# A change to a kernel

A Trainium2 kernel in raw Bass. Each change is traced through the code before it is run; then its result is given, and at the end why.

## The inputs

From the reference program:

~~~python
kernel_name = 'mk_xattn_ffn_d1_seqx_r4_1186a9'
~~~

The reference program's inputs, by name, type and shape:

~~~text
x: float32 [8, 256, 256]
ctx_1024: float32 [8, 77, 256]
mask_BxSxS2_ik1: int32 [8, 256, 77]
L0_xattn_gamma: float32 [256]
L0_xattn_beta: float32 [256]
L0_ffn_w_gate: float32 [256, 8]
L0_ffn_w_gate_up: float32 [8, 256, 2048]
L0_ffn_w_down: float32 [8, 1024, 256]
~~~

## The kernel

This version passes the check below. Parts that the changes do not touch are left out, as marked.

~~~python
from contextlib import ExitStack
import concourse.bass as bass
from concourse import mybir
F32 = mybir.dt.float32
F32R = mybir.dt.float32r
BF16 = mybir.dt.bfloat16
F16 = mybir.dt.float16
I32 = mybir.dt.int32
ALU = mybir.AluOpType
ACT = mybir.ActivationFunctionType
X = mybir.AxisListType.X
P = 128
OFF = -1e36
LOWEST = -3e38
TINY = 1.2e-38
EPS = 1e-5
def block_count(tokens, experts):
    return (2 * tokens - experts) // P + experts
def build(nc, x, ctx, mask, gamma, beta, w_gate, w_gate_up, w_down, out):
    B, S, D = x.shape
    T = ctx.shape[1]
    E, _, F2 = w_gate_up.shape
    F = F2 // 2
    KD = D // P
    TOK = B * S
    NT = TOK // P
    TPB = S // P
    NBLK = block_count(TOK, E)
    HALF = F // 2
    CH = HALF // P
    TE = T + E
    PIECE = 4 * D
    PIECES = (KD * F2 + F // P * D) // PIECE
    GU = KD * F2 // PIECE
    RAW = 3
    ROW = D + E
    BY_DVE = [10, 11, 15]
    BY_ACT = [t for t in range(NT) if t not in BY_DVE]
    MASKED = -2.0 ** 119
    ROUND = 1.5 * 2.0 ** 30
    QUOTA = 2
    PAIRS = B // 2
    FULL = TOK // P
    REGION = FULL * P
    VAL = D + 1
    EPS_COL = 16.0 * EPS ** 0.5
    CTX_AT = {0: 1, 2: 2, 3: 3}
    GROUPS = [range(0, 6), range(6, 12), range(12, 14), range(14, 16)]
    assert PIECES % RAW == 0 and NBLK % 2 == 1 and HALF == 512 and TPB == 2 and KD == 2 and F == PIECE and D == 2 * P and D == 16 ** 2
    assert E * FULL == P and TOK <= 2048 and NT == 16
    x_t = x.rearrange("b (p j) d -> p b j d", j=TPB)
# ... lines 52 to 54 left out
    rows_d = nc.dram_tensor("rows_d", (TOK + 1 + P, ROW), F32).ap()
    rows_t = rows_d[1:TOK + 1, :].rearrange("(b p j) d -> p b (j d)", b=B, j=TPB)
    with ExitStack() as stack:
        def sb(name, shape, dt=F32):
            return stack.enter_context(nc.sbuf_tensor(name, shape, dt))
        def sem(name):
            return stack.enter_context(nc.semaphore(name))
        ident = sb("ident", [P, P])
        before = sb("before", [P, P], BF16)
# ... lines 64 to 122 left out
        ends = sb("ends", [P, E])
# ... lines 124 to 137 left out
        past, past_x = (spent[:, i * NBLK * (E - 1):(i + 1) * NBLK * (E - 1)].rearrange("p (n e) -> p n e", e=E - 1) for i in range(2))
# ... lines 139 to 142 left out
        began = sb("began", [1, NBLK])
# ... lines 144 to 146 left out
        split_t = sb("split_t", [1, NBLK + 1], I32)
# ... lines 148 to 152 left out
        raw = sb("raw", [P, RAW, 4, D])
        w2 = sb("w2", [P, 2 * PIECES, 4, 2, D], F32R)
        tokT_hi = sb("tokT_hi", [P, 2, KD, P], F32R)
        tokT_lo = sb("tokT_lo", [P, 2, KD, P], F32R)
# ... lines 157 to 169 left out
        def place_sel(t):
            return (place_early if t < NT // 2 else place_late)[:, 2 * t % NT:2 * t % NT + 2, :]
        ban = token_sel[:, NT:2 * NT, :].rearrange("p n c -> p (n c)").bitcast(BF16)[:, 0:NT * T].rearrange("p (n t) -> p n t", t=T)
        bank = [stack.enter_context(nc.psum_tensor(f"bank{i}", [P, 512], F32)) for i in range(8)]
# ... lines 174 to 193 left out
        def over_e(ap, n):
            return ap.unsqueeze(2).to_broadcast([P, n, E])
        def over_t(ap, n):
            return ap.unsqueeze(1).to_broadcast([P, n, E])
        def tiles(b):
            return slice(TPB * b, TPB * (b + 1))
        def span(g):
            return slice(g[0], g[-1] + 1)
# ... lines 202 to 275 left out
        tables = sem("tables")
        expert_places = sem("expert_places")
        tables_set = sem("tables_set")
        top_set = sem("top_set")
        other_set = sem("other_set")
# ... lines 281 to 307 left out
        def arrival(b, s):
            return 8 * (b - s) + 16
        def later(b, n):
            return not isinstance(b, int) or b >= n
        def split_high(eng, c):
            eng.wait_ge(raw_in, 16 * (c + 1))
            eng.activation(w2[:, bass.ds(c % (2 * PIECES), 1), :, 0, :].rearrange("p a g d -> p (a g) d"),
                           raw[:, bass.ds(c % RAW, 1)].rearrange("p a g d -> p (a g) d"), ACT.Copy).then_inc(w_hi, 1)
        def split_low(eng, c):
            eng.wait_ge(w_hi, c + 1)
            piece = w2[:, bass.ds(c % (2 * PIECES), 1)]
            eng.tensor_tensor(piece[:, :, :, 1, :].rearrange("p a g d -> p (a g) d"),
                              raw[:, bass.ds(c % RAW, 1)].rearrange("p a g d -> p (a g) d"),
                              piece[:, :, :, 0, :].rearrange("p a g d -> p (a g) d").bitcast(F32),
                              ALU.subtract).then_inc(w_lo, 1)
        def pieces_due(eng, b):
            lo = eng.value_load(split_t[0:1, bass.ds(b, 1)], min_val=PIECES, max_val=PIECES * E)
            hi = eng.value_load(split_t[0:1, bass.ds(b + 1, 1)], min_val=PIECES, max_val=PIECES * E)
            return lo, hi
        def split_due(eng, pieces, split):
            lo, hi = pieces
            with eng.If(lo < hi):
                with eng.Fori(lo, hi) as c:
                    split(eng, c)
        block = stack.enter_context(nc.Block())
        @block.sync
        def _(sp):
            def load_x(b):
                sp.dma_start(x_sb[:, tiles(b), 0:D], x_t[:, b]).then_inc(x_in[b], 16)
# ... lines 337 to 349 left out
            def load_piece(e, i):
                c = PIECES * e + i
                if later(c, 1):
                    sp.wait_ge(raw_in, 16 * c)
# ... lines 354 to 375 left out
            for b in range(B):
                sp.wait_ge(x1_set, TPB * (b + 1))
                sp.dma_start(rows_t[:, b, :], x_sb[:, tiles(b), :].rearrange("p j d -> p (j d)")).then_inc(rows_out, 16)
                sp.dma_start(out_t[:, b], x_sb[:, tiles(b), 0:D]).then_inc(x1_out, 16)
                if 1 <= b < 1 + PIECES - RAW:
                    load_piece(0, RAW + b - 1)
            with sp.Fori(1, E) as e:
                for i in range(PIECES):
                    load_piece(e, i)
        @block.gpsimd
# ... lines 386 to 397 left out
            def x_rstd(b):
                pool.wait_ge(var1, b + 1)
                pool.tensor_tensor(rstd[:, tiles(b)], var_eps[:, tiles(b)], neg_half[:, 0:TPB], ALU.pow).then_inc(rstd1, 1)
            def scales(b):
                pool.wait_ge(squared, TPB * (b + 1))
                pool.tensor_tensor(att_scale[:, tiles(b)], att_var[:, tiles(b)], neg_half[:, 0:TPB], ALU.pow).then_inc(att_scale_set, 1)
            def values_gamma(b):
                pool.wait_ge(gamma_in, 16)
                pool.wait_ge(vals_set, b + 1)
                pool.tensor_tensor(vals_g[:, b, 0:D], vals[:, b, 1:D + 1], gamma_b[:], ALU.mult).then_inc(vals_g_set, 1)
# ... lines 408 to 450 left out
            def gather(b, at):
                if b >= 2:
                    pool.wait_ge(tokT_ps, b - 1)
                    pool.wait_ge(lead_set, b - 1)
                pool.indirect_dma_start(
                    out=tok[:, b % 2, :], out_offset=None,
                    in_=rows_d, in_offset=bass.IndirectOffsetOnAxis(ap=at, axis=0)).then_inc(tok_in[b % 2], 16)
            def add_beta(b):
                pool.wait_ge(beta_in, 16)
                pool.wait_ge(tok_in[b % 2], arrival(b, b % 2))
                pool.tensor_tensor(tok[:, b % 2, 0:D], tok[:, b % 2, 0:D], beta_b[:], ALU.add).then_inc(tok_beta, 1)
            def row_scale(b):
                pool.wait_ge(row_var_set, b + 1)
                s = b % 2
                pool.tensor_tensor(row_rstd[:, s:s + 1], row_var[:, s:s + 1], neg_half[:, 0:1], ALU.pow).then_inc(row_rstd_set, 1)
            def add(b):
                pool.wait_ge(y_set, b + 1)
                if b > 0:
                    pool.wait_ge(added, 16 * b)
                pool.indirect_dma_start(
                    out=out, out_offset=bass.IndirectOffsetOnAxis(ap=out_i[:, b:b + 1], axis=0),
                    in_=y_sb[:, b % 2, :], in_offset=None, compute_op=ALU.add).then_inc(added, 16)
# ... lines 473 to 503 left out
        def _(dve):
            done = {route: 0, tables: 0, index: 0}
            def after(chain):
                dve.wait_ge(chain, done[chain])
            def step(chain, ins):
                ins.then_inc(chain, 1)
                done[chain] += 1
            def ctx_means(i, b0, b1):
                dve.wait_ge(ctx_in[i], 16)
                dve.tensor_reduce(ctx_sum[:, b0:b1], vals[:, b0:b1, 1:D + 1], X, ALU.add).then_inc(ctx_sum_set, 1)
                dve.wait_ge(ctx_sum_set, i + 1)
                dve.tensor_scalar(ctx_mean[:, b0:b1], ctx_sum[:, b0:b1], -1.0 / D, None, ALU.mult).then_inc(ctx_mean_set, 1)
            def bans(i, b0, b1):
                dve.wait_ge(mask_in[i], 16)
                part = slice(TPB * b0, TPB * b1)
                dve.tensor_scalar(ban[:, part, :], cap[:, part, :].bitcast(I32), 0.0, MASKED, ALU.is_equal, ALU.mult).then_inc(ban_set, 1)
            def x_stats(b):
                dve.wait_ge(x_in[b], 16)
                for t in range(TPB * b, TPB * (b + 1)):
                    dve.bn_stats(stats[:, t, :], x_sb[:, t, 0:D]).then_inc(stats1, 1)
                for t in range(TPB * b, TPB * (b + 1)):
                    dve.wait_ge(stats1, t + 1)
                    dve.bn_aggr(mv[:, t, :], stats[:, t, :]).then_inc(mv1, 1)
                dve.wait_ge(mv1, TPB * (b + 1))
                dve.tensor_scalar(var_eps[:, tiles(b)], mv[:, tiles(b), 1], EPS, None, ALU.add).then_inc(var1, 1)
            def masked_logits(b):
                dve.wait_ge(logit_ps, b + 1)
                dve.tensor_reduce(most[:, tiles(b)], ps_logit[b % 2][:, :, 0:T], X, ALU.max).then_inc(most_set, 1)
                dve.wait_ge(bias_set, 1)
                dve.tensor_tensor(x_gate[:, tiles(b), :], ps_logit[b % 2][:, :, T:TE], over_t(bias_g[:], TPB),
                                  ALU.add).then_inc(x_gate_set, 1)
                dve.wait_ge(most_set, b + 1)
                dve.wait_ge(rstd1, b + 1)
                for t in range(TPB * b, TPB * (b + 1)):
                    dve.tensor_scalar(neg_max[:, t:t + 1], most[:, t:t + 1], rstd[:, t:t + 1], -1.0, ALU.mult, ALU.mult).then_inc(masked, 1)
            def x1(b):
                dve.wait_ge(att_scale_set, b + 1)
                dve.wait_ge(x_gate_set, b + 1)
                for t in range(TPB * b, TPB * (b + 1)):
                    dve.wait_ge(attg_ps, t + 1)
                    dve.scalar_tensor_tensor(out=x_sb[:, t, :], in0=ps_attg[t % 2], scalar=att_scale[:, t:t + 1],
                                             in1=x_sb[:, t, :], op0=ALU.mult, op1=ALU.add).then_inc(x1_set, 1)
# ... lines 546 to 564 left out
                step(route, dve.tensor_reduce(slot[:, part, 1], slot_c[:, part, :], X, ALU.max))
                step(route, dve.tensor_reduce(both[:, part], slot_c[:, part, :], X, ALU.add))
                after(route)
                step(route, dve.tensor_tensor(slot[:, part, 0], both[:, part], slot[:, part, 1], ALU.subtract))
                after(route)
                step(route, dve.tensor_scalar(hi[:, part, :], slot[:, part, :], 0.5 - P / 2, ROUND, ALU.add, ALU.add))
                after(route)
                dve.scalar_tensor_tensor(out=neg_lo[:, part, :], in0=hi[:, part, :], scalar=-ROUND, in1=slot[:, part, :],
                                         op0=ALU.add, op1=ALU.subtract).then_inc(parts_set, 1)
            def select(i, g):
                n, part = len(g), span(g)
                dve.wait_ge(parts_set, i + 1)
                after(route)
                dve.tensor_tensor(token_sel[:, 2 * g[0]:2 * (g[-1] + 1), :].rearrange("p (n c) q -> p n c q", c=2),
                                  count_hi[:].unsqueeze(1).unsqueeze(1).to_broadcast([P, n, 2, P]),
                                  hi[:, part, :].unsqueeze(3).to_broadcast([P, n, 2, P]), ALU.is_equal).then_inc(token_set, 1)
            def places(i, tiles_):
                dve.wait_ge(parts_set, i + 1)
                for t in tiles_:
                    for c in range(2):
                        dve.tensor_scalar(place_sel(t)[:, c, :], neg_count[:], neg_lo[:, t, c:c + 1], number[:, t:t + 1], ALU.is_equal, ALU.mult
                                          ).then_inc(last_place, 1)
            def row_stats(b, s, e):
                own = tok[:, s, bass.ds(D + e, 1)]
                if isinstance(b, int) and b == 0:
                    dve.wait_ge(tok_in[0], 16)
                    dve.wait_ge(beta_in, 16)
                    dve.tensor_tensor(tok[:, 0, 0:D], tok[:, 0, 0:D], beta_b[:], ALU.add).then_inc(tok_beta, 1)
                dve.wait_ge(tok_beta, b + 1)
                dve.bn_stats(row_stat[:, s, :], tok[:, s, 0:D]).then_inc(row_stats_set, 1)
                dve.max(top[:, s, :], tok[:, s, D:ROW]).then_inc(top_set, 1)
                dve.wait_ge(row_stats_set, b + 1)
                if not isinstance(b, int):
                    dve.sem_inc(row_seen, 1)
                dve.bn_aggr(row_mv[:, s, :], row_stat[:, s, :]).then_inc(row_mv_set, 1)
                dve.wait_ge(top_set, b + 1)
                dve.tensor_scalar(other[:, s:s + 1], own, top[:, s, 0:1], top[:, s, 1:2], ALU.subtract, ALU.subtract).then_inc(other_set, 1)
                dve.wait_ge(row_mv_set, b + 1)
                dve.tensor_scalar(tok[:, s, 0:D], tok[:, s, 0:D], row_mv[:, s, 0:1], None, ALU.subtract).then_inc(tok_set, 1)
                if later(b, 2):
                    dve.wait_ge(row_rstd_set, b - 1)
                dve.tensor_scalar(row_var[:, s:s + 1], row_mv[:, s, 1:2], EPS, None, ALU.add).then_inc(row_var_set, 1)
                dve.wait_ge(other_set, b + 1)
                dve.tensor_scalar(lead[:, s:s + 1], own, other[:, s:s + 1], 0.5, ALU.add, ALU.mult).then_inc(lead_set, 1)
            def per_block(ap, n):
                return ap[0:n, 0:E - 1].unsqueeze(1).to_broadcast([n, NBLK, E - 1])
            def block_columns():
                after(tables)
                step(tables, dve.tensor_scalar(jump[:], padded[:], -1.0 / P, float(FULL), ALU.mult, ALU.add))
                step(tables, dve.tensor_tensor(past[:], block_start[:].unsqueeze(2).to_broadcast([P, NBLK, E - 1]), per_block(ends, P), ALU.is_ge))
                after(tables)
                step(tables, dve.tensor_tensor(past_x[:], past[:], per_block(jump, P), ALU.mult))
                after(tables)
                step(tables, dve.tensor_reduce(column[:], past_x[:], X, ALU.add))
                after(tables)
                dve.scalar_tensor_tensor(out=column_sel[:], in0=column[:], scalar=part_no[:], in1=neg_block[:],
                                         op0=ALU.subtract, op1=ALU.is_equal).then_inc(column_sel_set, 1)
            def block_experts():
                step(tables, dve.tensor_reduce(expert_f[:], past[0:1], X, ALU.add))
                after(tables)
                step(tables, dve.tensor_copy(expert_t[:], expert_f[:]))
            ctx_means(0, 0, 2)
            dve.wait_ge(colsum_ps, 1)
            dve.scalar_tensor_tensor(out=wg_sb[:, :, 0, :], in0=ps_colsum.unsqueeze(1).to_broadcast([P, KD, E]), scalar=-1.0 / D,
                                     in1=w_gate_sb[:], op0=ALU.mult, op1=ALU.add).then_inc(centred_set, 1)
            bans(0, 0, 2)
            x_stats(0)
            dve.wait_ge(centred_set, 1)
            dve.wait_ge(cols_ps, 1)
            dve.scalar_tensor_tensor(out=wg_sb[:, :, 1, :], in0=wg_sb[:, :, 0, :], scalar=16.0,
                                     in1=ps_cols[:, 0:KD].unsqueeze(2).to_broadcast([P, KD, E]), op0=ALU.mult, op1=ALU.mult).then_inc(wg_set, 1)
            dve.tensor_tensor(wg_sb[:, :, 2, :], wg_sb[:, :, 0, :], ps_cols[:, KD:2 * KD].unsqueeze(2).to_broadcast([P, KD, E]),
                              ALU.mult).then_inc(wg_set, 1)
            dve.wait_ge(bias_ps, 1)
            dve.tensor_copy(bias_g[:], ps_bias).then_inc(bias_set, 1)
            masked_logits(0)
            x_stats(1)
            ctx_means(1, 2, 4)
            for i in range(B + 1):
                if i + 2 < B:
                    x_stats(i + 2)
                if i == 0:
                    bans(1, 2, B)
                if i == 3:
                    split_low(dve, 0)
                if i == 8:
                    select(1, GROUPS[1])
                    slots(2, GROUPS[2])
                if i + 1 < B:
                    masked_logits(i + 1)
                if i == 0:
                    ctx_means(2, 4, B)
                if i >= 1:
                    x1(i - 1)
                if i == 4:
                    dve.wait_ge(const, 16)
                    choose(GROUPS[0])
                if i == 5:
                    slots(0, GROUPS[0])
                    split_low(dve, 1)
                if i == 6:
                    select(0, GROUPS[0])
                    choose(GROUPS[1])
                if i == 7:
                    slots(1, GROUPS[1])
                    split_low(dve, 2)
                    choose(GROUPS[2])
            choose(GROUPS[3])
            places(1, BY_DVE[:2])
            slots(3, GROUPS[3])
            places(3, BY_DVE[2:])
            select(3, GROUPS[3])
            select(2, GROUPS[2])
            step(tables, dve.tensor_scalar(count_up[:], ps_count, float(P - 1), None, ALU.add))
            after(tables)
            step(tables, dve.tensor_scalar(blocks_i[:], count_up[:], P.bit_length() - 1, None, ALU.arith_shift_right))
            dve.wait_ge(token_ps, len(GROUPS))
            step(index, dve.tensor_scalar(spare_0[:], ps_token[:, 0:1], 0.0, spare_no[:], ALU.is_equal, ALU.mult))
            after(index)
            dve.tensor_tensor(gather_0[:], ps_token[:, 0:1], spare_0[:], ALU.add).then_inc(gather_0_set, 1)
            after(tables)
            step(tables, dve.tensor_scalar(padded[:], blocks_i[:], float(P), float(P), ALU.mult, ALU.max))
            after(tables)
            step(tables, dve.tensor_tensor(cum_part[:], up_to[:], padded[:].unsqueeze(1).to_broadcast([P, E, E]), ALU.mult))
            after(tables)
            step(tables, dve.tensor_reduce(ends[:], cum_part[:], X, ALU.add))
            after(tables)
            block_columns()
            block_experts()
            dve.wait_ge(packed_ps, 1)
            step(index, dve.tensor_scalar(spare_at[:], ps_packed, 0.0, spare_no[:], ALU.is_equal, ALU.mult))
            after(index)
            dve.tensor_tensor(gather_i[:], ps_packed, spare_at[:], ALU.add).then_inc(gather_set, 1)
            step(index, dve.tensor_tensor(row_f[:], ps_packed, spare_at[:], ALU.add))
            after(index)
            dve.tensor_scalar(out_i[:], row_f[:], -1.0, None, ALU.add).then_inc(out_set, 1)
            row_stats(0, 0, 0)
            def tok_low(b, s):
                dve.wait_ge(tokT_hi_set, b + 1)
                dve.tensor_tensor(tokT_lo[:, s], ps_tokT.rearrange("p (k c) -> p k c", k=KD), tokT_hi[:, s].bitcast(F32),
                                  ALU.subtract).then_inc(tokT_lo_set, 1)
            def gate_half(b, s, h):
                dve.wait_ge(gated_set, 2 * b + h + 1)
                if later(b, 1):
                    dve.wait_ge(aT_ps, 2 * b + h - 1)
                dve.scalar_tensor_tensor(out=act[:, h, :], in0=ps_u[h][:, :], scalar=row_rstd[:, s:s + 1], in1=gated[:, h, :],
                                         op0=ALU.mult, op1=ALU.mult).then_inc(act_set, 1)
            def act_low(b, h):
                dve.wait_ge(aT_hi_set, 2 * b + h + 1)
                dve.tensor_tensor(aT_lo[:, h], ps_aT[h][:, :].rearrange("p (k c) -> p k c", k=CH), aT_hi[:, h].bitcast(F32),
                                  ALU.subtract).then_inc(aT_lo_set, 1)
            def weighted(b, s):
                dve.wait_ge(share_beta_set, b + 1)
                dve.wait_ge(down_done, 2 * b + 2)
                if later(b, 1):
                    dve.wait_ge(y_set, b)
                dve.scalar_tensor_tensor(out=y_low[:], in0=ps_y[:, D:2 * D], scalar=share_at[:, s:s + 1], in1=share_beta[:, s, :],
                                         op0=ALU.mult, op1=ALU.add).then_inc(y_low_set, 1)
                if later(b, 2):
                    dve.wait_ge(added, 16 * (b - 1))
                dve.wait_ge(y_low_set, b + 1)
                dve.scalar_tensor_tensor(out=y_sb[:, s, :], in0=ps_y[:, 0:D], scalar=share_at[:, s:s + 1],
                                         in1=y_low[:], op0=ALU.mult, op1=ALU.add).then_inc(y_set, 1)
            def expert_of(b):
                return dve.value_load(expert_t[0:1, bass.ds(b, 1)], min_val=0, max_val=E - 1)
            def experts(b, s, last=False, ahead=True):
                gate_half(b, s, 0)
                act_low(b - 1, 1)
                if not last:
                    tok_low(b + 1, 1 - s)
                    pieces = pieces_due(dve, b)
                gate_half(b, s, 1)
                act_low(b, 0)
                weighted(b - 1, 1 - s)
                if ahead:
                    row_stats(b + 2, s, expert_of(b + 2))
                if not last:
                    split_due(dve, pieces, split_low)
            tok_low(0, 0)
            split_low(dve, 3)
            after(tables)
            step(tables, dve.tensor_scalar(expert_i[:], expert_t[:], 1, None, ALU.bitwise_and))
            step(tables, dve.tensor_scalar(weights_t[:], expert_f[:], float(PIECES), float(PIECES), ALU.mult, ALU.add))
            step(tables, dve.tensor_scalar(early_t[:], expert_f[:, 1:2], float(PIECES), float(GU), ALU.mult, ALU.add))
            after(tables)
            dve.tensor_scalar(place_t[:], expert_i[:], float(PIECES), None, ALU.mult).then_inc(expert_places, 1)
            row_stats(1, 1, expert_of(1))
            gate_half(0, 0, 0)
            tok_low(1, 1)
            split_low(dve, 4)
            step(tables, dve.tensor_tensor(past_x[0:1], past[0:1], per_block(ends, 1), ALU.mult))
            after(tables)
            step(tables, dve.tensor_reduce(began[:], past_x[0:1], X, ALU.max))
            gate_half(0, 0, 1)
            act_low(0, 0)
            after(tables)
            step(tables, dve.tensor_tensor(due[:, 0, :], block_start[0:1, :], began[:], ALU.subtract))
            step(tables, dve.tensor_scalar(due[:, 1, :], expert_f[:], float(PIECES), None, ALU.mult))
            after(tables)
            step(tables, dve.tensor_scalar(due[:, 0, :], due[:, 0, :], QUOTA / P, float(QUOTA + PIECES), ALU.mult, ALU.add))
            step(tables, dve.tensor_scalar(due[:, 2, :], due[:, 1, :], 2.0 * PIECES, float(PIECES * E), ALU.add, ALU.min))
            step(tables, dve.tensor_scalar(due[:, 3, :], due[:, 1, :], float(PIECES), None, ALU.add))
            after(tables)
            step(tables, dve.tensor_tensor(due[:, 0, :], due[:, 0, :], due[:, 1, :], ALU.add))
            after(tables)
            step(tables, dve.tensor_tensor(due[:, 0, 0:NBLK - 1], due[:, 0, 0:NBLK - 1], due[:, 3, 1:NBLK], ALU.max))
            after(tables)
            step(tables, dve.tensor_tensor(split_t[:, 1:NBLK + 1], due[:, 0, :], due[:, 2, :], ALU.min))
            after(tables)
            dve.memset(split_t[:, 0:1], PIECES).then_inc(tables_set, 1)
            split_low(dve, PIECES - 1)
            row_stats(2, 0, expert_of(2))
            split_due(dve, pieces_due(dve, 0), split_low)
            experts(1, 1)
            experts(2, 0)
            with dve.Fori(1, NBLK // 2 - 1) as i:
                experts(2 * i + 1, 1)
                experts(2 * i + 2, 0)
            experts(NBLK - 2, 1, ahead=False)
            experts(NBLK - 1, 0, last=True, ahead=False)
            act_low(NBLK - 1, 1)
            weighted(NBLK - 1, 0)
        @block.scalar
        def _(act_e):
            act_e.dma_start(vals[:, 0:2, 1:D + 1], ctx_t[:, 0:2, :]).then_inc(ctx_in[0], 16)
            act_e.dma_start(w_gate_sb[:], w_gate.rearrange("(k p) e -> p k e", p=P)).then_inc(wg_in, 16)
            act_e.dma_start(cap[:, 0:4, :].rearrange("p (b j) t -> p b (j t)", j=TPB).bitcast(I32), mask_t[:, 0:2, :]).then_inc(mask_in[0], 16)
            act_e.wait_ge(const, 2)
            act_e.activation(exp_ready[:], neg_half[:, 0:1], ACT.Exp)
            def centre(b):
                act_e.wait_ge(ctx_mean_set, min(b // 2, 2) + 1)
                act_e.activation(vals[:, b, 1:D + 1], vals[:, b, 1:D + 1], ACT.Identity, bias=ctx_mean[:, b:b + 1]).then_inc(vals_set, 1)
            def copy_ctxT(g):
                act_e.wait_ge(ctxT_ps, g + 1)
                act_e.activation(ctxT[:, 2 * g:2 * g + 2, :, 0:T], ps_ctxT, ACT.Copy, scale=1.0 / 16).then_inc(ctxT_set, 1)
            def copy_ctxg(g):
                act_e.wait_ge(ctxg_ps, g + 1)
                act_e.activation(vals_g[:, 2 * g:2 * g + 2, D:ROW], ps_ctxg[g], ACT.Copy).then_inc(ctxg_set, 1)
            def copy_xT(b):
                act_e.wait_ge(xT_ps, b + 1)
                if b >= 2:
                    act_e.wait_ge(logit_ps, b - 1)
                act_e.activation(xT[:, b % 2], ps_xT, ACT.Copy).then_inc(xT_set, 1)
            def exps(b):
                act_e.wait_ge(masked, TPB * (b + 1))
                act_e.wait_ge(x_gate_set, b + 1)
                for j in range(TPB):
                    t = TPB * b + j
                    act_e.activation(probs[:, b % 2, j, :], ps_logit[b % 2][:, j, 0:T], ACT.Exp, bias=neg_max[:, t:t + 1],
                                     scale=rstd[:, t:t + 1]).then_inc(probs_set, 1)
            def copy_pT(b):
                act_e.wait_ge(pT_ps, b + 1)
                if b >= 2:
                    act_e.wait_ge(attg_ps, TPB * (b - 1))
                act_e.activation(probsT[:, b % 2], ps_pT[b % 2], ACT.Copy).then_inc(pT_set, 1)
            def square(t):
                act_e.wait_ge(att_ps, t + 1)
                if t >= 2:
                    act_e.wait_ge(squared, t - 1)
                act_e.activation(tok[:, t % 2, 0:D + 1], ps_att[t % 2], ACT.Square, scale=1.0 / 16,
                                 accum_out=att_var[:, t:t + 1]).then_inc(squared, 1)
            def places(tiles_):
                for t in tiles_:
                    act_e.wait_ge(parts_set, [i for i, h in enumerate(GROUPS) if t in h][0] + 1)
                    for c in range(2):
                        act_e.activation(place_sel(t)[:, c, :], neg_count[:], ACT.Abs, bias=neg_lo[:, t, c:c + 1], scale=-1.0
                                         ).then_inc(apart_set, 1)
                for t in tiles_:
                    act_e.wait_ge(apart_set, 2 * (BY_ACT.index(t) + 1))
                    act_e.activation(place_sel(t), place_sel(t), ACT.Relu, bias=number[:, t:t + 1], scale=neg_number[:, t:t + 1]
                                     ).then_inc(place_set, 1)
            centre(0)
            centre(1)
            copy_xT(0)
            copy_ctxT(0)
            copy_xT(1)
            for i in range(B + 1):
                if i >= 1:
                    copy_pT(i - 1)
                if i < B:
                    exps(i)
                if i - 1 in CTX_AT:
                    copy_ctxg(CTX_AT[i - 1])
                if i >= 1:
                    square(TPB * (i - 1))
                    square(TPB * (i - 1) + 1)
                if i + 2 < B:
                    copy_xT(i + 2)
                if i < 3:
                    centre(2 * i + 2)
                    centre(2 * i + 3)
                if i in CTX_AT:
                    copy_ctxT(CTX_AT[i])
                if i == 0:
                    copy_ctxg(0)
                if 2 <= i < 5:
                    split_high(act_e, i - 2)
                if i >= 6:
                    places(range(2 * (i - 6), 2 * (i - 5)))
            places(range(6, 8))
            places(range(8, 10))
            places(range(12, 14))
            places(range(14, 15))
            act_e.activation(silu_ready[:], neg_half[:, 0:1], ACT.Silu)
            split_high(act_e, 3)
            act_e.wait_ge(gather_0_set, 1)
            act_e.activation(table[:], ps_token, ACT.Copy).then_inc(table_set, 1)
            act_e.wait_ge(tableT_ps, 1)
            act_e.activation(tableT[:], ps_tableT, ACT.Copy).then_inc(tableT_set, 1)
            def tok_high(b, s):
                act_e.wait_ge(tokT_ps, b + 1)
                act_e.activation(tokT_hi[:, s], ps_tokT.rearrange("p (k c) -> p k c", k=KD), ACT.Copy).then_inc(tokT_hi_set, 1)
            def silu(b, s, h):
                act_e.wait_ge(gu_ps, 2 * b + h + 1)
                act_e.wait_ge(row_rstd_set, b + 1)
                if later(b, 1):
                    act_e.wait_ge(act_set, 2 * b + h - 1)
                act_e.activation(gated[:, h, :], ps_g[h][:, :], ACT.Silu, scale=row_rstd[:, s:s + 1]).then_inc(gated_set, 1)
            def act_high(b, h):
                act_e.wait_ge(aT_ps, 2 * b + h + 1)
                if later(b, 1):
                    act_e.wait_ge(down_done, 2 * b + h - 1)
                act_e.activation(aT_hi[:, h], ps_aT[h][:, :].rearrange("p (k c) -> p k c", k=CH), ACT.Copy).then_inc(aT_hi_set, 1)
            def weigh(b, s):
                act_e.wait_ge(lead_set, b + 1)
                if later(b, 2):
                    act_e.wait_ge(y_set, b - 1)
                act_e.activation(odds[:, s:s + 1], lead[:, s:s + 1], ACT.Tanh, scale=row_rstd[:, s:s + 1]).then_inc(odds_set, 1)
                act_e.wait_ge(odds_set, b + 1)
                act_e.activation(share_at[:, s:s + 1], odds[:, s:s + 1], ACT.Copy, bias=0.5, scale=0.5).then_inc(share_set, 1)
                act_e.wait_ge(share_set, b + 1)
                act_e.activation(share_beta[:, s, :], beta_b[:], ACT.Copy, scale=share_at[:, s:s + 1]).then_inc(share_beta_set, 1)
            def experts(b, s, last=False):
                silu(b, s, 0)
                act_high(b - 1, 1)
                weigh(b, s)
                if not last:
                    tok_high(b + 1, 1 - s)
                    pieces = pieces_due(act_e, b)
                silu(b, s, 1)
                act_high(b, 0)
                if not last:
                    split_due(act_e, pieces, split_high)
            tok_high(0, 0)
            split_high(act_e, 4)
            silu(0, 0, 0)
            weigh(0, 0)
            split_high(act_e, 5)
            tok_high(1, 1)
            silu(0, 0, 1)
            act_high(0, 0)
            act_e.wait_ge(tables_set, 1)
            split_due(act_e, pieces_due(act_e, 0), split_high)
            experts(1, 1)
            experts(2, 0)
            with act_e.Fori(1, NBLK // 2 - 1) as i:
                experts(2 * i + 1, 1)
                experts(2 * i + 2, 0)
            experts(NBLK - 2, 1)
            experts(NBLK - 1, 0, last=True)
            act_high(NBLK - 1, 1)
        @block.tensor
        def _(pe):
            def spin(n, to):
                for _ in range(n):
                    pe.matmul(to[:, :].rearrange("p (a c) -> p a c", a=4), ones[:], ones[:].unsqueeze(1).to_broadcast([P, 4, P]),
                              start=True, stop=True)
            def turn_ctx(g):
                pe.wait_ge(vals_set, 2 * (g + 1))
                if g == 1:
                    pe.wait_ge(ctxT_set, 1)
                if g > 1:
                    pe.wait_ge(ctxg_set, g)
                for b in range(2):
                    for k in range(KD):
                        ins = pe.transpose(ps_ctxT[:, b, k, :], vals[:, 2 * g + b, 1 + k * P:1 + (k + 1) * P], ident[0:T, 0:T])
                ins.then_inc(ctxT_ps, 1)
            def gate_ctx(g):
                pe.wait_ge(ctxT_set, g + 1)
                pe.wait_ge(wg_set, 2)
                for b in range(2):
                    for k in range(KD):
                        ins = pe.matmul(ps_ctxg[g][:, b, :], ctxT[:, 2 * g + b, k, 0:T], wg_sb[:, k, 1, :], start=(k == 0), stop=(k == KD - 1))
                ins.then_inc(ctxg_ps, 1)
            def turn_x(b):
                pe.wait_ge(x_in[b], 16)
                if b >= 1:
                    pe.wait_ge(xT_set, b)
                    spin(1 if b < 4 else 0, bank[0])
                for j in range(TPB):
                    for k in range(KD):
                        ins = pe.transpose(ps_xT[:, KD * j + k, :], x_sb[:, TPB * b + j, k * P:(k + 1) * P], ident[:])
                ins.then_inc(xT_ps, 1)
            def logits(b):
                pe.wait_ge(xT_set, b + 1)
                pe.wait_ge(ctxT_set, b // 2 + 1)
                pe.wait_ge(ctxw_set, 1)
                pe.wait_ge(ban_set, min(b // 2, 1) + 1)
                if b >= 2:
                    pe.wait_ge(pT_set, b - 1)
                    spin(2 if b == 2 else 1, bank[2 + b % 2])
                for j in range(TPB):
                    for k in range(KD):
                        pe.matmul(ps_logit[b % 2][:, j, :], xT[:, b % 2, KD * j + k, :], ctxT[:, b, k, :],
                                  start=(k == 0), stop=False, skip_group_check=True)
                    ins = pe.matmul(ps_logit[b % 2][:, j, 0:T], ident_b[:], ban[:, TPB * b + j, :], start=False, stop=True,
                                    skip_group_check=True)
                ins.then_inc(logit_ps, 1)
            def turn_probs(b):
                pe.wait_ge(probs_set, TPB * (b + 1))
                for j in range(TPB):
                    ins = pe.transpose(ps_pT[b % 2][:, j, :], probs[:, b % 2, j, :], ident[:])
                ins.then_inc(pT_ps, 1)
            def values(b):
                pe.wait_ge(pT_set, b + 1)
                pe.wait_ge(eps_col_set, 1)
                pe.wait_ge(bias_set, 1)
                pe.wait_ge(vals_set, b + 1)
                for j in range(TPB):
                    t = TPB * b + j
                    if t >= 2:
                        pe.wait_ge(squared, t - 1)
                    pe.matmul(ps_att[j], probsT[:, b % 2, j, :], vals[:, b, :], start=True, stop=True).then_inc(att_ps, 1)
            def values_gamma(b):
                pe.wait_ge(vals_g_set, b + 1)
                pe.wait_ge(ctxg_set, b // 2 + 1)
                for j in range(TPB):
                    t = TPB * b + j
                    if t >= 2:
                        pe.wait_ge(x1_set, t - 1)
                    pe.matmul(ps_attg[j], probsT[:, b % 2, j, :], vals_g[:, b, :], start=True, stop=True).then_inc(attg_ps, 1)
            def ranks(i, g):
                if i == 0:
                    pe.wait_ge(begin_set, 2)
                    pe.wait_ge(ctxg_set, PAIRS)
                    pe.matmul(bank[7][:, 0:(NT + 1) * E], ones_f[:], begin[:], start=True, stop=True, skip_group_check=True)
                else:
                    pe.wait_ge(rank_read, i)
                pe.wait_ge(chosen_set, i + 1)
                for t in g:
                    pe.matmul(ps_rank[:, t, :], before[:], chosen[:, t, :], start=False, stop=True, skip_group_check=True)
                    ins = pe.matmul(ps_rank[:, t + 1:NT + 1, :], ones[:], chosen[:, t, :].unsqueeze(1).to_broadcast([P, NT - t, E]),
                                    start=False, stop=True, skip_group_check=True)
                ins.then_inc(rank_ps, 1)
            def tokens(i, g):
                for t in g:
                    pe.wait_ge(token_set, (1, 2, 4, 3)[i])
                    if t in BY_ACT:
                        pe.wait_ge(place_set, BY_ACT.index(t) + 1)
                    else:
                        pe.wait_ge(last_place, 2 * (BY_DVE.index(t) + 1))
                    for c in range(2):
                        ins = pe.matmul(ps_token, place_sel(t)[:, c, :], token_sel[:, 2 * t + c, :], start=(t == 0 and c == 0), stop=True,
                                        skip_group_check=True)
                ins.then_inc(token_ps, 1)
            pe.wait_ge(const, 1)
            spin(8, bank[3])
            pe.wait_ge(const, 4)
            turn_x(0)
            pe.wait_ge(wg_in, 16)
            for k in range(KD):
                ins = pe.matmul(ps_colsum, ones_f[:], w_gate_sb[:, k, :], start=(k == 0), stop=(k == KD - 1))
            ins.then_inc(colsum_ps, 1)
            spin(2, bank[3])
            turn_ctx(0)
            spin(1, bank[3])
            pe.wait_ge(cols_in, 32)
            pe.transpose(ps_cols, cols_row[:], ident[0:2 * KD, 0:2 * KD]).then_inc(cols_ps, 1)
            spin(4, bank[3])
            pe.wait_ge(const, 5)
            logits(0)
            spin(1, bank[3])
            pe.wait_ge(wg_set, 2)
            for k in range(KD):
                ins = pe.matmul(ps_bias, ones_f[:], wg_sb[:, k, 2, :], start=(k == 0), stop=(k == KD - 1))
            ins.then_inc(bias_ps, 1)
            turn_x(1)
            spin(6, bank[3])
            for i in range(B + 1):
                if i + 2 < B:
                    turn_x(i + 2)
                if i >= 1:
                    values(i - 1)
                if i + 1 < B:
                    logits(i + 1)
                if i in CTX_AT:
                    turn_ctx(CTX_AT[i])
                if i >= 1:
                    values_gamma(i - 1)
                if i < B:
                    turn_probs(i)
                if i == 0:
                    gate_ctx(0)
                if i in CTX_AT:
                    gate_ctx(CTX_AT[i])
                if i == 5:
                    ranks(0, GROUPS[0])
                if i == 7:
                    ranks(1, GROUPS[1])
            ranks(2, GROUPS[2])
            spin(3, bank[2])
            tokens(0, GROUPS[0])
            pe.wait_ge(x1_set, NT)
            spin(3, bank[2])
            ranks(3, GROUPS[3])
            spin(4, bank[2])
            tokens(1, GROUPS[1])
            spin(4, bank[2])
            tokens(2, GROUPS[2])
            spin(4, bank[2])
            tokens(3, GROUPS[3])
            spin(4, bank[2])
            pe.wait_ge(gather_0_set, 1)
            spin(4, bank[2])
            pe.wait_ge(table_set, 1)
            pe.wait_ge(gather_0_set, 1)
            pe.matmul(ps_tableT, table[:], ident_b[:], start=True, stop=True).then_inc(tableT_ps, 1)
            spin(4, bank[2])
            pe.wait_ge(tableT_set, 1)
            pe.wait_ge(column_sel_set, 1)
            pe.matmul(ps_packed, tableT[:], column_sel[:], start=True, stop=True).then_inc(packed_ps, 1)
            spin(5, bank[2])
            pe.wait_ge(tok_in[0], 16)
            spin(2, bank[2])
            pe.wait_ge(row_stats_set, 1)
            spin(2, bank[2])
            def turn_tok(b, s):
                pe.wait_ge(tok_set, b + 1)
                if later(b, 1):
                    pe.wait_ge(tokT_lo_set, b)
                for k in range(KD):
                    ins = pe.transpose(ps_tokT[:, k * P:(k + 1) * P], tok[:, s, k * P:(k + 1) * P], ident[:])
                ins.then_inc(tokT_ps, 1)
            def gate_up(b, s, h, place):
                if h == 0:
                    pe.wait_ge(tokT_lo_set, b + 1)
                if later(b, 1):
                    pe.wait_ge(act_set, 2 * b + h - 1)
                for k in range(KD):
                    if not later(b, 1) and h == 0:
                        pe.wait_ge(w_lo, (k + 1) * (GU // KD))
                    for tokens_, part in ((tokT_hi, 0), (tokT_hi, 1), (tokT_lo, 0)):
                        for half, ps in ((0, ps_g[h]), (1, ps_u[h])):
                            w = w2[:, bass.ds(place + k * (GU // KD) + half, 1), 2 * h:2 * h + 2, part, :]
                            ins = pe.matmul(ps[:, :], tokens_[:, s, k, :], w.rearrange("p a g d -> p (a g) d"),
                                            start=(k == 0 and tokens_ is tokT_hi and part == 0),
                                            stop=(k == KD - 1 and tokens_ is tokT_lo))
                ins.then_inc(gu_ps, 1)
            def turn_act(b, h):
                pe.wait_ge(act_set, 2 * b + h + 1)
                if later(b, 1):
                    pe.wait_ge(aT_lo_set, 2 * b + h - 1)
                for c in range(CH):
                    ins = pe.transpose(ps_aT[h][:, c * P:(c + 1) * P], act[:, h, c * P:(c + 1) * P], ident[:])
                ins.then_inc(aT_ps, 1)
            def down(b, h, place):
                pe.wait_ge(aT_lo_set, 2 * b + h + 1)
                if h == 0 and later(b, 1):
                    pe.wait_ge(y_set, b)
                for c in range(CH):
                    w = w2[:, bass.ds(place + GU + h, 1), c, :, :]
                    pe.matmul(ps_y[:, :], aT_hi[:, h, c, :], w.rearrange("p a t d -> p (a t d)"),
                              start=(h == 0 and c == 0), stop=False, skip_group_check=True)
                    ins = pe.matmul(ps_y[:, 0:D], aT_lo[:, h, c, :], w[:, :, 0, :].rearrange("p a d -> p (a d)"),
                                    start=False, stop=(h == 1 and c == CH - 1), skip_group_check=True)
                ins.then_inc(down_done, 1)
            def place_of(b):
                return pe.value_load(place_t[0:1, bass.ds(b, 1)], min_val=0, max_val=PIECES)
            def weights_there(b):
                pe.wait_ge(w_lo, pe.value_load(weights_t[0:1, bass.ds(b, 1)], min_val=PIECES, max_val=PIECES * E))
            def experts(b, s, place_before=None, last=False, place=None):
                if place is None:
                    place = place_of(b)
                if later(b, 2):
                    weights_there(b)
                else:
                    pe.wait_ge(w_lo, early)
                gate_up(b, s, 0, place)
                if place_before is None:
                    place_before = place_of(b - 1)
                turn_act(b - 1, 1)
                if not later(b, 2):
                    pe.wait_ge(w_lo, PIECES)
                down(b - 1, 0, place_before)
                if not last:
                    turn_tok(b + 1, 1 - s)
                gate_up(b, s, 1, place)
                turn_act(b, 0)
                down(b - 1, 1, place_before)
                return place
            turn_tok(0, 0)
            gate_up(0, 0, 0, 0)
            gate_up(0, 0, 1, 0)
            pe.wait_ge(expert_places, 1)
            place = place_of(1)
            early = pe.value_load(early_t[0:1, 0:1], min_val=GU, max_val=PIECES * E)
            turn_tok(1, 1)
            pe.wait_ge(out_set, 1)
            turn_act(0, 0)
            place = experts(1, 1, 0, place=place)
            experts(2, 0, place)
            with pe.Fori(1, NBLK // 2 - 1) as i:
                place = experts(2 * i + 1, 1)
                experts(2 * i + 2, 0, place)
            place = experts(NBLK - 2, 1)
            place = experts(NBLK - 1, 0, place, last=True)
            turn_act(NBLK - 1, 1)
            down(NBLK - 1, 0, place)
            down(NBLK - 1, 1, place)
_INS = ["x", "ctx_1024", "mask_BxSxS2_ik1", "L0_xattn_gamma", "L0_xattn_beta", "L0_ffn_w_gate", "L0_ffn_w_gate_up",
        "L0_ffn_w_down"]
def kernel(**inputs):
    import numpy as np
    import concourse.bacc as bacc
    from concourse.bass_utils import run_bass_kernel_spmd as run
    nc = bacc.Bacc("TRN2", target_bir_lowering=False, num_devices=1)
    arrays, args = {}, []
    for name in _INS:
        a = np.ascontiguousarray(inputs[name])
        arrays[f"in_{name}"] = a
        args.append(nc.dram_tensor(f"in_{name}", a.shape, mybir.dt.from_np(a.dtype), kind="ExternalInput").ap())
    B, S, D = inputs["x"].shape
    out = nc.dram_tensor("out", (B * S + P, D), F32, kind="ExternalOutput").ap()
    build(nc, *args, out)
    result = run(nc, [arrays], core_ids=[0])
    return result.results[0]["out"][0:B * S].reshape(B, S, D)
~~~

## The check

Each version is built for the chip and then run in the instruction-level simulator with its race detector on. The run must end, and the outputs must be finite and agree with the reference within bounds. A version can fail by a data race, a semaphore race, a deadlock, NaN or inf, wrong values, a read of memory that it has not written, or a refusal by the build. The simulator fills memory that was never written with NaN and refuses most reads of bytes that still belong to an earlier tile.

## Change 1, to the kernel above

~~~diff
--- before.py
+++ after.py
@@ -752,11 +752,13 @@
             gate_half(0, 0, 0)
             tok_low(1, 1)
             split_low(dve, 4)
-            step(tables, dve.tensor_tensor(past_x[0:1], past[0:1], per_block(ends, 1), ALU.mult))
-            after(tables)
-            step(tables, dve.tensor_reduce(began[:], past_x[0:1], X, ALU.max))
             gate_half(0, 0, 1)
             act_low(0, 0)
+            split_low(dve, PIECES - 1)
+            row_stats(2, 0, expert_of(2))
+            step(tables, dve.tensor_tensor(past_x[0:1], past[0:1], per_block(ends, 1), ALU.mult))
+            after(tables)
+            step(tables, dve.tensor_reduce(began[:], past_x[0:1], X, ALU.max))
             after(tables)
             step(tables, dve.tensor_tensor(due[:, 0, :], block_start[0:1, :], began[:], ALU.subtract))
             step(tables, dve.tensor_scalar(due[:, 1, :], expert_f[:], float(PIECES), None, ALU.mult))
@@ -772,8 +774,6 @@
             step(tables, dve.tensor_tensor(split_t[:, 1:NBLK + 1], due[:, 0, :], due[:, 2, :], ALU.min))
             after(tables)
             dve.memset(split_t[:, 0:1], PIECES).then_inc(tables_set, 1)
-            split_low(dve, PIECES - 1)
-            row_stats(2, 0, expert_of(2))
             split_due(dve, pieces_due(dve, 0), split_low)
             experts(1, 1)
             experts(2, 0)
@@ -1069,9 +1069,8 @@
             ranks(3, GROUPS[3])
             spin(4, bank[2])
             tokens(1, GROUPS[1])
-            spin(4, bank[2])
+            spin(5, bank[2])
             tokens(2, GROUPS[2])
-            spin(4, bank[2])
             tokens(3, GROUPS[3])
             spin(4, bank[2])
             pe.wait_ge(gather_0_set, 1)
~~~

### Trace

1. Hunks in order.
 - Hunk 1 (DVE): the `past_x[0:1]` product and the `began` reduce move below `gate_half(0, 0, 1)` and `act_low(0, 0)`. `split_low(dve, PIECES - 1)` and `row_stats(2, 0, expert_of(2))` move above them. Touched, among others: `past_x`, `began`, w2 slot 5, tok slot 0, `row_mv`, `row_var`, `lead`; semaphores `tables`, `w_lo`, `row_stats_set`, `top_set`, `lead_set`.
 - Hunk 2 (DVE): the same two calls vanish between the memset of `split_t[:, 0:1]` and `split_due(dve, pieces_due(dve, 0), split_low)`.
 - Hunk 3 (PE): one spin before `tokens(2, ...)` grows from 4 to 5; the spin of 4 before `tokens(3, ...)` goes. Both target bank[2].

2. Constants: D=256, KD=2, F=1024, F2=2048, PIECE=1024, PIECES=(4096+2048)/1024=6, GU=4. So `split_low(dve, PIECES - 1)` is piece 5.

3. Could early piece 5 deadlock? It waits `w_hi` >= 6. ACT issues `split_high(act_e, 5)` before `act_e.wait_ge(tables_set, 1)`, so it does not depend on DVE's later memset. `raw` slot 5%3=2 needs piece 2 consumed, long done. No cycle.

4. Could early `row_stats(2, 0, ...)` deadlock? It waits `tok_beta` >= 3, which needs `gather(2)`: `tokT_ps` >= 1 and `lead_set` >= 1, both met by block 0. It also waits `row_rstd_set` >= 1, from block 0's `row_scale`. The pool's call order is left out; among the printed lines `tables_set` is waited on only by ACT. No cycle appears.

5. Is `lead[:, 0:1]` overwritten before `weigh(0, 0)` reads it? ACT runs `weigh(0, 0)` before `split_high(act_e, 5)`. DVE's wait for `w_hi` >= 6 still precedes `row_stats(2, ...)`. ScalarE is strict FIFO, so this closes. `row_rstd[:, 0:1]` is read by `gate_half(0, 0, 1)`, which still precedes the `row_var_set` increment to 3; the pool's extra waits are left out.

6. `expert_of(2)` reads `expert_t`. Its copy was a `step(tables, ...)`, and `after(tables)` before `expert_i` covers it, as it covers `expert_of(1)`.

7. Moved table steps: `past_x` product, `after(tables)`, `began` reduce, then the retained `after(tables)` before `due[:, 0, :]`. `done[tables]` counts in emission order, so each wait gets its full number. What `spent` shares storage with is left out.

8. The removed instructions in hunk 2. The tail is now: `step(tables, dve.tensor_tensor(split_t[:, 1:NBLK + 1], ...))`, `after(tables)`, `dve.memset(split_t[:, 0:1], PIECES).then_inc(tables_set, 1)`, and immediately `pieces_due(dve, 0)`. That function does `lo = eng.value_load(split_t[0:1, bass.ds(b, 1)], ...)` with b=0, which is `split_t[0:1, 0:1]`, the very word the memset writes. `hi` reads column 1, which `after(tables)` orders.

9. Is the `lo` read ordered behind the memset by anything? The memset raises `tables_set`, not `tables`, and no DVE line waits on `tables_set`. `after(tables)` stands before the memset. Between memset and load no wait remains.

10. What ordered it before? `row_stats(2, ...)` lay between. Its `bn_stats` was queued behind the memset and `dve.wait_ge(row_stats_set, b + 1)` waited for 3. VectorE is strict FIFO, so bn_stats finishing implied the memset had finished. Both wait and instruction now precede the memset.

11. Does program order on one queue suffice? The Trainium skill on VectorE says the DRAIN does not make a same-engine read-after-write safe without a semaphore, with stale reads measured. Its PSUM page adds that the sequencer waits only for earlier instructions to be dispatched, not completed. A register load has no closer guarantee in the printed code. The load can see the old word, so write and read of `split_t[0:1, 0:1]` are unordered. ACT's load is safe behind `tables_set` >= 1.

12. Hunk 3: `spin` contains no wait. Bank[2] spins run on PE alone in program order, and `tokens(3, ...)` keeps its `token_set` and `place_set`/`last_place` waits. It changes time only.

13. Weighing: slot reuse and progress hold on the printed lines. The fault is the DVE `value_load` of `split_t[0:1, 0:1]` directly after its memset. It is present on every schedule because no semaphore links the pair. The forecast is that the race detector reports it before any value comparison.

Verdict before the run: it fails with a data race (chance of passing: 8 in 100).

### Result

The version failed with a data race.

~~~text
RaceCondition: Single-core race (core 0)
READ(split_t) without proper synchronization with prior op WRITE(split_t) which is DVE instruction #216, but this READ is only synchronized with DVE instructions through #215.
Prior Instruction I-1344 : DVE Memset wait:S[tables]>=24 out=[dt.int32@split_t_set:[[40, 1], [1, 1]]] mode=Const constant=6  update:S[tables_set]++1
Current Instruction I-1346 : DVE TensorLoad out=[R[DVE_tmp_load_split_t_1345]] in=[dt.int32@split_t_set:[[40, 1], [1, 1]]] 
~~~

## Trying a fix

Steps 8 to 10 found this fault: memset I-1344, DVE instruction #216, writes `split_t` column 0, and TensorLoad I-1346 reads it while synchronized only through #215. The load needs a DVE wait on the memset's own `tables_set` increment; placing it there keeps the early split and row statistics.

~~~diff
--- before.py
+++ after.py
@@ -775,4 +775,5 @@
             after(tables)
             dve.memset(split_t[:, 0:1], PIECES).then_inc(tables_set, 1)
+            dve.wait_ge(tables_set, 1)
             split_due(dve, pieces_due(dve, 0), split_low)
             experts(1, 1)
~~~

The memset raises `tables_set` on completion, so both loads of `pieces_due(dve, 0)` now follow it; the column 1 write is already covered by `after(tables)`. The memset precedes the wait in the same queue, so the wait cannot deadlock. The remaining risk is a second fault from the earlier `row_stats(2, 0, ...)` or the moved table steps, whose pool partners and storage are left out. Its printed slot waits hold, which makes a pass likely. Chance of passing: 88 in 100.

The patched version passed the check.

The run confirms that the added wait closes the fault under the check; the patched version was not run on a chip. It cures the race with a wait on the write that the load reads. Keeping `row_stats(2, 0, ...)` below the memset would also mend it, but takes back part of the change. The forecast's pass despite left-out pool lines held; no hunk was tested alone.

## Why change 1 failed

The deciding rule comes from the message: a read must be synchronized with the write, also on one engine. The Trainium skill's VectorE page agrees for data operands. Before the change, a wait for the result of a later `bn_stats` stood in front of the load and covered the memset on the in-order engine. A chip would likely be harmed: a stale `lo` would set wrong bounds for the `split_low` loop. Not run.

The trace in hindsight. The forecast was right. Steps 8 to 11 decided it, and they hold. The recounts hold: PIECES 6, GU 4, `raw` slot 2, `w_hi` 6, `tok_beta` 3, `row_rstd_set` 1. Steps 4, 5 and 7 leaned partly on left-out lines: the pool's call order and what shares storage with `spent`. The patched version keeps the early `split_low`, the early `row_stats` and the changed spins, so its pass settles those doubts for the simulator only.

To carry over. When work is moved out from between a write and a read of the same bytes, such as a register load on the same engine, check whether a wait inside the moved work was the only proof that the write had finished.
